# A change to a kernel

A Trainium2 kernel in Tile. Each change is traced through the code before it is run; then its result is given, and at the end why.

## The reference

~~~python
import numpy as np
import jax
import jax.numpy as jnp
def _softmax(x, axis=-1):
    return jax.nn.softmax(x, axis=axis)
def _gelu(x):
    return jax.nn.gelu(x, approximate=True)
def _silu(x):
    return jax.nn.silu(x)
def _sigmoid(x):
    return jax.nn.sigmoid(x)
def _layernorm(x, axis=-1, eps=1e-05):
    m = jnp.mean(x, axis=axis, keepdims=True)
    v = jnp.var(x, axis=axis, keepdims=True)
    return (x - m) / jnp.sqrt(v + eps)
def _scatter_add(tgt, idx, src, axis=0):
    return tgt.at[idx].add(src)
def _segment_sum(src, seg, n):
    return jax.ops.segment_sum(src, seg, n)
kernel_name = 'mk_cond_seq_d2_seqx_r4_95e627'
def setup_inputs(seed: int=0):
    np.random.seed(seed)
    _w = jnp.asarray
    def _rec_inputs():
        import jax
        import jax.numpy as jnp
        _rk = jax.random.key(seed)
        x = 1.648e-05 + 1 * jax.random.normal(jax.random.fold_in(_rk, 1), (4, 512, 288), jnp.float32)
        _lenS = 512 - jax.random.randint(jax.random.fold_in(_rk, 7), (4,), 0, max(1, 512 // 4) + 1, jnp.int32)
        _lenS2 = 512 - jax.random.randint(jax.random.fold_in(_rk, 8), (4,), 0, max(1, 512 // 4) + 1, jnp.int32)
        cond_1152 = 0.00914911 + 1.00357 * jax.random.normal(jax.random.fold_in(_rk, 11), (4, 288), jnp.float32)
        return (x, cond_1152)
    x, cond_1152 = _rec_inputs()
    def _L0_cond_setup():
        import jax, jax.numpy as jnp
        import numpy as np
        NUM_HEADS = 16
        NUM_EXPERTS = 4
        TOP_K = 2
        LN_EPS = 1e-06
        def _ln(h):
            mu = jnp.mean(h, axis=-1, keepdims=True)
            var = jnp.var(h, axis=-1, keepdims=True)
            return (h - mu) * jax.lax.rsqrt(var + LN_EPS)
        def _modulate(h, shift, scale):
            return h * (1.0 + scale[:, None, :]) + shift[:, None, :]
        key = jax.random.key(seed)
        ks = jax.random.split(key, 12)
        B, N, C = (8, 256, 288)
        H = 4 * C
        E = NUM_EXPERTS
        s = 0.02
        return {'x': jax.random.normal(ks[0], (B, N, C), jnp.float32), 'c': jax.random.normal(ks[1], (B, C), jnp.float32), 'w_adaln': jax.random.normal(ks[2], (C, 6 * C), jnp.float32) * s, 'b_adaln': jnp.zeros((6 * C,), jnp.float32), 'w_qkv': jax.random.normal(ks[3], (C, 3 * C), jnp.float32) * s, 'b_qkv': jnp.zeros((3 * C,), jnp.float32), 'w_proj': jax.random.normal(ks[4], (C, C), jnp.float32) * s, 'b_proj': jnp.zeros((C,), jnp.float32), 'w_gate': jax.random.normal(ks[5], (C, E), jnp.float32) * s, 'w1': jax.random.normal(ks[6], (E, C, H), jnp.float32) * s, 'b1': jnp.zeros((E, H), jnp.float32), 'w2': jax.random.normal(ks[7], (E, H, C), jnp.float32) * s, 'b2': jnp.zeros((E, C), jnp.float32)}
    _L0_cond_all = _L0_cond_setup()
    _L0_cond_in = {k: v for k, v in _L0_cond_all.items() if k in ('w_adaln', 'b_adaln', 'w_qkv', 'b_qkv', 'w_proj', 'b_proj', 'w_gate', 'w1', 'b1', 'w2', 'b2')}
    del _L0_cond_all
    def _L1_cond_setup():
        import jax, jax.numpy as jnp
        import numpy as np
        from jax.scipy.linalg import expm
        N, D, COND_DIM = (288, 64, 288)
        B, T = (16, 256)
        def _rotation(cond, W, b):
            v = jax.nn.silu(cond) @ W.T + b
            iu, ju = jnp.triu_indices(D, k=1)
            A = jnp.zeros((cond.shape[0], D, D), dtype=v.dtype)
            A = A.at[:, iu, ju].set(v).at[:, ju, iu].set(-v)
            return expm(A)
        key = jax.random.key(seed)
        k1, k2, k3, k4, k5 = jax.random.split(key, 5)
        x = jax.random.normal(k1, (B, T, N), dtype=jnp.float32)
        cond = jax.random.normal(k2, (B, COND_DIM), dtype=jnp.float32)
        P = jax.random.normal(k3, (N, D), dtype=jnp.float32)
        n_skew = D * (D - 1) // 2
        bound = 1.0 / np.sqrt(COND_DIM)
        W = jax.random.uniform(k4, (n_skew, COND_DIM), minval=-bound, maxval=bound, dtype=jnp.float32)
        b = jax.random.uniform(k5, (n_skew,), minval=-bound, maxval=bound, dtype=jnp.float32)
        return {'x': x, 'cond': cond, 'P': P, 'W': W, 'b': b}
    _L1_cond_all = _L1_cond_setup()
    _L1_cond_in = {k: v for k, v in _L1_cond_all.items() if k in ('P', 'W', 'b')}
    del _L1_cond_all
    return {'x': x, 'cond_1152': cond_1152, 'L0_cond_w_adaln': _L0_cond_in['w_adaln'], 'L0_cond_b_adaln': _L0_cond_in['b_adaln'], 'L0_cond_w_qkv': _L0_cond_in['w_qkv'], 'L0_cond_b_qkv': _L0_cond_in['b_qkv'], 'L0_cond_w_proj': _L0_cond_in['w_proj'], 'L0_cond_b_proj': _L0_cond_in['b_proj'], 'L0_cond_w_gate': _L0_cond_in['w_gate'], 'L0_cond_w1': _L0_cond_in['w1'], 'L0_cond_b1': _L0_cond_in['b1'], 'L0_cond_w2': _L0_cond_in['w2'], 'L0_cond_b2': _L0_cond_in['b2'], 'L1_cond_P': _L1_cond_in['P'], 'L1_cond_W': _L1_cond_in['W'], 'L1_cond_b': _L1_cond_in['b']}
def reference(x, cond_1152, L0_cond_w_adaln, L0_cond_b_adaln, L0_cond_w_qkv, L0_cond_b_qkv, L0_cond_w_proj, L0_cond_b_proj, L0_cond_w_gate, L0_cond_w1, L0_cond_b1, L0_cond_w2, L0_cond_b2, L1_cond_P, L1_cond_W, L1_cond_b):
    import jax
    import jax.numpy as jnp
    def _L0_cond_ref(x, c, w_adaln, b_adaln, w_qkv, b_qkv, w_proj, b_proj, w_gate, w1, b1, w2, b2):
        import jax, jax.numpy as jnp
        import numpy as np
        NUM_HEADS = 16
        NUM_EXPERTS = 4
        TOP_K = 2
        LN_EPS = 1e-06
        def _ln(h):
            mu = jnp.mean(h, axis=-1, keepdims=True)
            var = jnp.var(h, axis=-1, keepdims=True)
            return (h - mu) * jax.lax.rsqrt(var + LN_EPS)
        def _modulate(h, shift, scale):
            return h * (1.0 + scale[:, None, :]) + shift[:, None, :]
        B, N, C = x.shape
        nh = NUM_HEADS
        hd = C // nh
        mod = jax.nn.silu(c) @ w_adaln + b_adaln
        sh_msa, sc_msa, g_msa, sh_mlp, sc_mlp, g_mlp = jnp.split(mod, 6, axis=-1)
        h = _modulate(_ln(x), sh_msa, sc_msa)
        qkv = (h @ w_qkv + b_qkv).reshape(B, N, 3, nh, hd).transpose(2, 0, 3, 1, 4)
        q, k, v = (qkv[0], qkv[1], qkv[2])
        attn = jax.nn.softmax(jnp.einsum('bhqd,bhkd->bhqk', q, k) * hd ** (-0.5), axis=-1)
        o = jnp.einsum('bhqk,bhkd->bhqd', attn, v).transpose(0, 2, 1, 3).reshape(B, N, C)
        o = o @ w_proj + b_proj
        x = x + g_msa[:, None, :] * o
        xn = _modulate(_ln(x), sh_mlp, sc_mlp)
        xf = xn.reshape(-1, C)
        gate_logits = xf @ w_gate
        topk_logits, topk_idx = jax.lax.top_k(gate_logits, TOP_K)
        gates = jax.nn.softmax(topk_logits, axis=-1)
        cw = jnp.sum(jax.nn.one_hot(topk_idx, NUM_EXPERTS, dtype=xf.dtype) * gates[..., None], axis=1)
        hmid = jax.nn.gelu(jnp.einsum('tc,ech->eth', xf, w1) + b1[:, None, :], approximate=True)
        eo = jnp.einsum('eth,ehc->etc', hmid, w2) + b2[:, None, :]
        moe = jnp.einsum('te,etc->tc', cw, eo).reshape(B, N, C)
        return x + g_mlp[:, None, :] * moe
    def _L1_cond_ref(x, cond, P, W, b):
        import jax, jax.numpy as jnp
        import numpy as np
        from jax.scipy.linalg import expm
        N, D, COND_DIM = (288, 64, 288)
        B, T = (16, 256)
        def _rotation(cond, W, b):
            v = jax.nn.silu(cond) @ W.T + b
            iu, ju = jnp.triu_indices(D, k=1)
            A = jnp.zeros((cond.shape[0], D, D), dtype=v.dtype)
            A = A.at[:, iu, ju].set(v).at[:, ju, iu].set(-v)
            return expm(A)
        U, _ = jnp.linalg.qr(P)
        R = _rotation(cond, W, b)
        z = jnp.einsum('btn,nd->btd', x, U)
        z_rot = jnp.einsum('btd,bde->bte', z, R)
        x_rot = x + jnp.einsum('btd,nd->btn', z_rot - z, U)
        return x_rot
    x = _L0_cond_ref(x, cond_1152, L0_cond_w_adaln, L0_cond_b_adaln, L0_cond_w_qkv, L0_cond_b_qkv, L0_cond_w_proj, L0_cond_b_proj, L0_cond_w_gate, L0_cond_w1, L0_cond_b1, L0_cond_w2, L0_cond_b2)
    x = _L1_cond_ref(x, cond_1152, L1_cond_P, L1_cond_W, L1_cond_b)
    return x
~~~

## The kernel

This version passes the check below. Parts that the changes do not touch are left out, as marked.

~~~python
import math
from contextlib import ExitStack
import concourse.bass as bass
import concourse.tile as tile
from concourse import mybir
from concourse.bass import ds, ts
from concourse.masks import make_identity
from concourse._compat import with_exitstack
F32 = mybir.dt.float32
I32 = mybir.dt.int32
AF = mybir.ActivationFunctionType
ALU = mybir.AluOpType
AX = mybir.AxisListType
PSUM = bass.MemoryType.PSUM
DRAM = bass.MemoryType.DRAM
P = 128
HD = 18
HQ = 32
# ... lines 19 to 22 left out
HALVES = 2
CAPS = (640, 576, 576, 512)
FIRST = (0, 640, 1216, 1792)
SLOTS = 2304
ROW = 288 + 2 * 4
# ... lines 28 to 65 left out
):
    nc = tc.nc
    B, N, C = x.shape
    CC = C // 3
    NK = 3
    NT = N // P
    TT = B * NT
    NG = w_qk.shape[2] // P
    NH = NG * 4
    E, _, H = w1.shape
    NF = H // P
# ... lines 77 to 79 left out
    const = ctx.enter_context(tc.tile_pool(name="const", bufs=1))
    big = ctx.enter_context(tc.tile_pool(name="big", bufs=1))
# ... lines 82 to 85 left out
    nc.gpsimd.affine_select(
# ... lines 87 to 90 left out
        base=-HD,
        pattern=[[-HQ, 4], [0, HQ]],
        channel_multiplier=1,
# ... lines 94 to 99 left out
    xs = big.tile([P, TT, C], F32, name="xs")
# ... lines 101 to 136 left out
    with tc.tile_pool(name="ada", bufs=1) as ada, tc.tile_pool(
# ... lines 138 to 183 left out
    with tc.tile_pool(name="skew", bufs=1, side="right") as skew, tc.tile_pool(
# ... lines 185 to 204 left out
        at = 0
# ... lines 206 to 217 left out
    with ExitStack() as s1:
# ... lines 219 to 221 left out
        small = s1.enter_context(tc.tile_pool(name="small", bufs=4))
# ... lines 223 to 417 left out
        def route(b):
# ... lines 419 to 448 left out
            m2, k2 = top(2)
# ... lines 450 to 464 left out
        NN = B * NG
# ... lines 466 to 488 left out
    with ExitStack() as s2:
        rot = s2.enter_context(tc.tile_pool(name="rot", bufs=1))
        rs2 = s2.enter_context(tc.tile_pool(name="rs2", bufs=2))
        hp = s2.enter_context(tc.tile_pool(name="hp", bufs=2))
        accp = s2.enter_context(tc.tile_pool(name="accp", bufs=1))
        fin = s2.enter_context(tc.tile_pool(name="fin", bufs=1))
        dram = s2.enter_context(tc.tile_pool(name="dram", bufs=1, space=DRAM))
# ... lines 496 to 515 left out
        half = rot.tile([D, 1], F32, name="half")
# ... lines 517 to 617 left out
        for k in range(SQUARINGS):
# ... lines 619 to 626 left out
            for i in range(2):
                nc.vector.copy_predicated(
                    XY[:, i],
                    need[:, k, :].bitcast(I32).unsqueeze(2).to_broadcast([D, B, D]),
# ... lines 631 to 653 left out
        acc = accp.tile([P, TT, C], F32, name="acc")
        for b in range(B):
# ... lines 656 to 658 left out
            cwT = fin.tile([E, N], F32, tag="cwT", name=f"cwT{b}")
# ... lines 660 to 664 left out
        def expert(e, b):
            w1s, w2s = weights[e], weights2[e]
            hm = hp.tile([P, NF, N], F32, tag="hm", name=f"hm{e}{b}")
            for f in range(NF):
# ... lines 669 to 677 left out
                nc.scalar.activation(
                    hm[:, f, :], ph, AF.Gelu_apprx_tanh, bias=b1s[:, e, f : f + 1]
                )
            for t in range(NT):
                po = ps_o.tile([P, C], F32, tag="o", name=f"pe{e}{b}{t}")
                for f in range(NF):
                    nc.tensor.matmul(
                        po,
                        hm[:, f, ts(t, P)],
# ... lines 687 to 699 left out
        def finish(b):
            for t in range(NT):
                i = b * NT + t
                nc.vector.tensor_mul(acc[:, i, :], acc[:, i, :], gates[:, 1, b, :])
                nc.vector.tensor_add(xs[:, i, :], xs[:, i, :], acc[:, i, :])
            xT = fin.tile([CC, NK, N], F32, tag="xT", name=f"xT{b}")
            for k in range(NK):
                pt = ps_f.tile([P, N], F32, tag="f", name=f"pxT{b}{k}")
                for t in range(NT):
                    nc.tensor.transpose(
                        pt[:CC, ts(t, P)], xs[:, b * NT + t, ds(k * CC, CC)], ident
# ... lines 711 to 721 left out
            zT = fin.tile([D, N], F32, tag="zT", name=f"zT{b}")
            nc.scalar.copy(zT, pz[:D, :])
            for t in range(NT):
                po = ps_o.tile([P, C], F32, tag="o", name=f"py{b}{t}")
                nc.tensor.matmul(po, zT[:, ts(t, P)], uT, start=True, stop=True)
                nc.vector.tensor_add(
                    xs[:, b * NT + t, :], po, xs[:, b * NT + t, :]
                )
            nc.sync.dma_start(
                out=out[b].rearrange("(t p) c -> p t c", p=P),
                in_=xs[:, b * NT : (b + 1) * NT, :],
# ... lines 733 to 766 left out
):
    nc = tc.nc
    B, N, C = x.shape
    CC = C // 3
    NK = 3
    NT = N // P
    TT = B * NT
    NG = w_qk.shape[2] // P
    NH = NG * 4
    E, _, H = w1.shape
    NF = H // P
# ... lines 778 to 791 left out
    const = ctx.enter_context(tc.tile_pool(name="const", bufs=1))
    big = ctx.enter_context(tc.tile_pool(name="big", bufs=1))
    ident = const.tile([P, P], F32, name="ident")
    make_identity(nc, ident)
    neghalf = const.tile([P, NT], F32, name="neghalf")
    nc.gpsimd.memset(neghalf, -0.5)
    xs = big.tile([P, TT, C], F32, name="xs")
# ... lines 799 to 801 left out
    UR = big.tile([CC, NK, B, D], F32, name="UR")
    stat = big.tile([P, 2, B * NG], F32, name="stat")
    norms = big.tile([P, BH + 1], F32, name="norms")
    XY = big.tile([2 * D, 2, BH, D], F32, name="XY")
    modT = big.tile([CC, 2, NK, B], F32, name="modT")
    gates = big.tile([P, 2, B, C], F32, name="gates")
# ... lines 808 to 814 stand in the diff
    b1r = const.tile([P, HALVES, E, NF], F32, name="b1r")
    numbers, wxs = {}, []
    def expert_weights(i):
        w1s = wxs[0].tile([P, 2, H], F32, tag="w1s", name=f"w1s{i}")
        w1r = wxs[0].tile([P, NF // 2 + 1, P], F32, tag="w1r", name=f"w1r{i}")
# ... lines 820 to 827 left out
        w = w1[ds(numbers[i], 1)]
# ... lines 829 to 832 left out
        for g in range(4):
            part = blocks[:, g // 2 :: 2, :]
            nc.sync.dma_start(out=w1r[ts(g, HQ), : part.shape[1], :], in_=part)
        return w1s, w1r
    def expert_weights2(i):
        w2s = hp.tile([P, NF, C], F32, tag="w2s", name=f"w2s{i}", bufs=2)
        nc.sync.dma_start(
            out=w2s,
            in_=w2[ds(numbers[i], 1)].rearrange("o (f p) c -> p (o f) c", p=P),
# ... lines 842 to 852 left out
    small = ctx.enter_context(tc.tile_pool(name="small", bufs=4))
    rot = ctx.enter_context(tc.tile_pool(name="rot", bufs=1))
    rs2 = ctx.enter_context(tc.tile_pool(name="rs2", bufs=2))
    wp = rt.tile([P, NG, C], F32, name="wp")
    with ExitStack() as s1:
# ... lines 858 to 865 left out
        cs = const.tile([CC, NK, B], F32, name="cs")
        nc.sync.dma_start(out=cs, in_=cT)
        for t in range(NT):
            nc.sync.dma_start(out=xs[:, t, :], in_=x[0, ts(t, P), :])
# ... lines 870 to 873 left out
        row01 = const.tile([2 * HQ, C], F32, name="row01")
        nc.vector.memset(row01, 0.0)
        for i in range(2):
            nc.scalar.dma_start(
                out=row01[i * HQ : i * HQ + B, :],
                in_=b_adaln[ds(i * C, C)].partition_broadcast(B),
# ... lines 880 to 884 left out
        scp = const.tile([CC, NK, HQ], F32, name="scp")
# ... lines 886 to 888 left out
        warm = const.tile([1, 1], F32, name="warm")
# ... lines 890 to 921 left out
        def compact(item, copy):
            w = wqk[:CC, :, item, :].rearrange("p k (h d) -> p k h d", d=HD)
            for at, i, h, n in parts_of(item):
                heads = raws[int(h >= HS)].rearrange("p k t (h r) -> p k t h r", r=HQ)
                copy(w[:, :, ds(at, n), :], heads[:, :, i, ds(h - HS * (h >= HS), n), :HD])
            w = wqk[CC : CC + 1, 0, item, :].rearrange("o (h d) -> o h d", d=HD)
            b = braw.rearrange("o (c r t g) -> o t g c r", c=4, t=2, g=NG)
            for at, i, g, c, n in in_groups(item):
                copy(w[:, ds(at, n), :], b[:, i, g, ds(c, n), :HD])
# ... lines 931 to 937 left out
        bp = const.tile([P, C], F32, name="bp")
        wgT = const.tile([CC, NK, E], F32, name="wgT")
        b1s = const.tile([P, E, NF], F32, name="b1s")
        def late_loads():
# ... lines 942 to 944 left out
            for i in range(4):
                nc.sync.dma_start(
                    out=badr[i * HQ : i * HQ + B, :],
                    in_=b_adaln[ds((2 + i) * C, C)].partition_broadcast(B),
# ... lines 949 to 952 left out
            for b in range(1, B):
                nc.sync.dma_start(
                    out=xs[:, b * NT : (b + 1) * NT, :],
# ... lines 956 to 994 left out
        below = const.tile([P, P], F32, name="below")
        nc.gpsimd.memset(below, 1.0)
        nc.gpsimd.affine_select(
# ... lines 998 to 1001 left out
            base=0,
            pattern=[[1, P]],
            channel_multiplier=-1,
        )
        every = const.tile([P, P], F32, name="every")
        nc.gpsimd.memset(every, 1.0)
        behind = const.tile([D, D], F32, name="behind")
        nc.gpsimd.memset(behind, 1.0)
        nc.gpsimd.affine_select(
# ... lines 1011 to 1014 left out
            base=0,
            pattern=[[-1, D]],
            channel_multiplier=1,
        )
        nc.gpsimd.memset(norms, 0.0)
        nextslot = const.tile([P, HALVES, E], F32, name="nextslot")
        lastslot = const.tile([P, HALVES, E], F32, name="lastslot")
        bounds = const.tile([P, 2, E, E], F32, name="bounds")
        expert = const.tile([P, E, E], F32, name="expert")
        ranks = const.tile([P, E, E], F32, name="ranks")
        tie = const.tile([P, E], F32, name="tie")
        for e in range(E):
            nc.gpsimd.memset(bounds[:, 0, :, e : e + 1], float(FIRST[e]))
            nc.gpsimd.memset(bounds[:, 1, :, e : e + 1], float(FIRST[e] + CAPS[e]))
# ... lines 1029 to 1040 stand in the diff
        empty = const.tile([P, ROW], F32, name="empty")
        nc.gpsimd.memset(empty[:, :C], 0.0)
        nc.gpsimd.memset(empty[:, C:], 1.0e6)
        def moments(b, which):
            st = small.tile([P, NT, 6], F32, tag="st", name=f"st{which}{b}")
            mv = small.tile([P, NT, 2], F32, tag="mv", name=f"mv{which}{b}")
            def of(t):
                nc.vector.bn_stats(st[:, t, :], xs[:, b * NT + t, :])
# ... lines 1049 to 1065 left out
        def normalized(b, which, mv, rs):
            xh = rt.tile([P, NT, C], F32, tag="xh", name=f"xh{which}{b}", bufs=2)
            for t in range(NT):
                if (b, which) != (0, 0):
                    nc.scalar.activation(
                        xh[:, t, :],
                        xs[:, b * NT + t, :],
# ... lines 1073 to 1077 left out
                nc.vector.tensor_scalar(
                    xh[:, t, :],
                    xs[:, b * NT + t, :],
# ... lines 1081 to 1086 left out
        def turned_of(b, which, xh, k):
            pt = bank([P, N], f"pt{which}{b}{k}")
            for t in range(NT):
                nc.tensor.transpose(
                    pt[:CC, ts(t, P)], xh[:, t, ds(k * CC, CC)], ident
# ... lines 1092 to 1096 left out
                pt[:CC, :],
                AF.Identity,
                bias=modT[:, 2 * which, k, b : b + 1],
                scale=modT[:, 2 * which + 1, k, b : b + 1],
            )
# ... lines 1102 to 1111 stand in the diff
            rows = small.tile([P, C], F32, tag="og", name="wgrows", bufs=2)[:E]
            wgd = dram.tile([E, C], F32, name="wgd")
            def turn():
                pw = bank([P, N], "pwg")
                for k in range(NK):
# ... lines 1117 to 1128 left out
        def other_modulation():
            rows = ada.tile([P, C], F32, name="modrows")
            mdr = dram.tile([4, B, C], F32, name="mdr")
# ... lines 1132 to 1160 left out
        def skew_matrices(between):
# ... lines 1162 to 1165 left out
            udr = dram.tile([D, B, D], F32, name="udr")
# ... lines 1167 to 1205 left out
            def stores(part):
                for at, (r, to, i, lo, n) in enumerate(runs[part::8]):
                    (nc.sync, nc.gpsimd)[at % 2].dma_start(
                        out=udr[r, :, ds(to, n)],
                        in_=row[i * HQ : i * HQ + B, ds(lo, n)],
# ... lines 1211 to 1233 left out
            return (
# ... lines 1235 to 1239 left out
                + [lambda part=part: stores(part) for part in range(8)]
# ... lines 1241 to 1244 left out
        def rotations():
# ... lines 1246 to 1259 left out
            def norm():
                for k in range(SQUARINGS_FAST):
                    nc.gpsimd.memset(bounds_of[:, k, :], THETA2 * 4.0**k)
                for h in range(2):
                    at = ts(h, D)
                    nc.vector.tensor_copy(
                        I2[at], ident[at, at].unsqueeze(1).to_broadcast([D, BH, D])
# ... lines 1267 to 1278 left out
            def levels():
# ... lines 1280 to 1286 left out
                nc.vector.tensor_tensor(
                    need,
                    norms[:, :BH].unsqueeze(1).to_broadcast([P, SQUARINGS_FAST, BH]),
# ... lines 1290 to 1360 left out
        def triangular():
# ... lines 1362 to 1365 left out
            NN = rot.tile([D, 2, D], F32, name="NN")
# ... lines 1367 to 1485 left out
            def half():
# ... lines 1487 to 1553 left out
        def project(b, part, queue=nc.gpsimd):
# ... lines 1555 to 1611 left out
            heads = range(part * HS, min(part * HS + HS, NH))
            return (
                [
                    Split(lambda i=i: lead(i), lambda led, i=i: product(led, i))
                    for i in range(2 if part < 2 else 1)
# ... lines 1617 to 1638 left out
        def gather(step):
# ... lines 1640 to 1644 left out
            for c in range(4):
                nc.tensor.matmul(
                    avs[n][ts(c, HQ), :],
                    vts[b % 2][:, t, ds((4 * g + c) * (HD + 1), HQ)],
# ... lines 1649 to 1652 left out
        def normalize(n):
# ... lines 1654 to 1656 left out
            rdr = dram.tile([4, N], F32, name=f"rdr{n}")
# ... lines 1658 to 1682 left out
        def residual(b):
            gb = small.tile([P, C], F32, tag="gb", name=f"gb{b}", bufs=2)
            nc.gpsimd.tensor_tensor(gb, gates[:, 0, b, :], bp, ALU.mult)
            for t in range(NT):
                xt = xs[:, b * NT + t, :]
# ... lines 1688 to 1693 left out
        def merge(b):
# ... lines 1695 to 1706 left out
            def tile_of(po, t):
# ... lines 1708 to 1711 left out
                xt = xs[:, b * NT + t, :]
# ... lines 1713 to 1719 left out
        def route(b):
            xr = rt.tile([P, NT, ROW], F32, tag="xr", name=f"xr{b}", bufs=B // HALVES)
# ... lines 1722 to 1739 left out
        scattered = [[] for _ in range(HALVES)]
# ... lines 1741 to 1743 left out
        def choose(b, xr):
            h, b1 = divmod(b, BH)
            tiles = ds(b1 * NT, NT)
            if b1 == 0:
                halves[h] = (
                    small.tile([P, 2, TH, E], F32, tag="kk", name=f"kk{h}", bufs=2),
                    small.tile([P, TH, 2, E], F32, tag="raw", name=f"raw{h}", bufs=2),
                    small.tile([P, TH, E], F32, tag="both", name=f"both{h}", bufs=2),
# ... lines 1752 to 1754 left out
            kk, raw, both, sums, xrs = halves[h]
            xrs.append(xr)
            k1, k2 = kk[:, 0, tiles, :], kk[:, 1, tiles, :]
# ... lines 1758 to 1771 left out
            def weights_of():
                def top(i, eq):
                    m = small.tile([P, NT], F32, tag=f"m{i}", name=f"m{i}{b}")
                    nc.vector.tensor_reduce(m, lg, AX.X, ALU.max)
                    nc.vector.tensor_tensor(
                        eq, lg, m.unsqueeze(2).to_broadcast([P, NT, E]), ALU.is_equal
# ... lines 1778 to 1781 left out
                    nc.vector.tensor_tensor(
                        eq, eq, first.unsqueeze(2).to_broadcast([P, NT, E]), ALU.is_equal
# ... lines 1784 to 1787 left out
                m2 = top(2, k2)
                g2 = small.tile([P, NT], F32, tag="g2", name=f"g2{b}")
                nc.vector.tensor_sub(g2, m2, m1)
                kept.append(g2)
            def ratio():
                nc.scalar.activation(kept[0], kept[0], AF.Exp)
            def choices():
                nc.vector.tensor_add(both[:, tiles, :], k1, k2)
                if b1 == 0:
# ... lines 1797 to 1807 stand in the diff
                g1 = small.tile([P, NT], F32, tag="g1", name=f"g1{b}")
                nc.vector.tensor_scalar_add(g1, g2, 1.0)
                nc.vector.reciprocal(g1, g1)
                nc.vector.tensor_mul(g2, g2, g1)
                kg = small.tile([P, NT, E], F32, tag="kg", name=f"kg{b}")
                cb = raw[:, tiles, 0, :]
                nc.vector.tensor_tensor(
                    cb, k1, g1.unsqueeze(2).to_broadcast([P, NT, E]), ALU.mult
                )
                nc.vector.tensor_tensor(
                    kg, k2, g2.unsqueeze(2).to_broadcast([P, NT, E]), ALU.mult
                )
                nc.vector.tensor_add(cb, cb, kg)
            def ranks_of():
                pc = bank([P, N], f"pc{h}")
                pn = pc[:, TH * E : (TH + 1) * E]
                nc.tensor.matmul(
                    pc[:, : TH * E],
                    below,
                    both.rearrange("p t e -> p (t e)"),
# ... lines 1828 to 1849 left out
                nc.vector.tensor_tensor(
                    more,
                    size.unsqueeze(1).to_broadcast([P, E, E]),
                    size.unsqueeze(2).to_broadcast([P, E, E]),
# ... lines 1854 to 1857 left out
                nc.vector.tensor_tensor(
                    has, ranks, size.unsqueeze(1).to_broadcast([P, E, E]), ALU.is_equal
# ... lines 1860 to 1863 left out
                for half in range(2):
                    part = ts(half, P // 2)
                    nc.vector.tensor_copy(
                        number[part, E : E + 1], number[part, half + 1 : half + 2]
# ... lines 1868 to 1870 left out
                nc.vector.tensor_tensor(
                    ends_,
                    bounds,
                    has.rearrange("p r e -> p e r").unsqueeze(1).to_broadcast([P, 2, E, E]),
# ... lines 1875 to 1881 left out
            def by_rank():
                has = kept[2]
                of = small.tile([P, TH * 2, E, E], F32, tag="of", name=f"of{h}", bufs=1)
                nc.vector.tensor_tensor(
                    of,
                    raw.rearrange("p t k e -> p (t k) e")
                    .unsqueeze(2)
                    .to_broadcast([P, TH * 2, E, E]),
                    has.unsqueeze(1).to_broadcast([P, TH * 2, E, E]),
                    ALU.mult,
                )
                for i, xr_ in enumerate(xrs):
                    nc.vector.tensor_reduce(
                        xr_[:, :, C:],
                        of[:, ds(i * NT * 2, NT * 2)].rearrange(
# ... lines 1897 to 1902 left out
                nc.vector.tensor_tensor(
                    bias,
                    b1s.rearrange("p e f -> p f e")
                    .unsqueeze(1)
                    .to_broadcast([P, E, NF, E]),
                    has.unsqueeze(2).to_broadcast([P, E, NF, E]),
# ... lines 1909 to 1911 left out
            def slots_of():
                pos, _, firsts = kept[1:]
                pos = pos[:, :TH, :]
                def all_(m):
                    return m.unsqueeze(1).to_broadcast([P, TH, E])
# ... lines 1917 to 1924 left out
                nc.vector.tensor_tensor(
                    over, kk, pos.unsqueeze(1).to_broadcast([P, 2, TH, E]), ALU.mult
# ... lines 1927 to 1929 left out
                where = small.tile([P, 2, TH], I32, tag="where", name=f"where{h}", bufs=2)
                nc.vector.tensor_copy(where, idx)
                def scatter(t, i):
                    made = nc.gpsimd.indirect_dma_start(
                        out=slots[h],
                        out_offset=bass.IndirectOffsetOnAxis(
                            ap=where[:, i, t : t + 1], axis=0
                        ),
                        in_=xrs[t // NT][:, t % NT, :],
                        in_offset=None,
                        bounds_check=SLOTS - 1,
                        oob_is_err=False,
# ... lines 1942 to 1970 left out
        NN = B * NG
# ... lines 1972 to 1992 left out
        ST = CAPS[0] // P
        NB = 2
        XROW = ROW - C + 3 * P
        TILES = (5, 5, 4, 4)
        LOADED = (0, CAPS[0], FIRST[2] + 64, FIRST[3])
        def load_slots(i, pool, tag, bufs, queue=nc.sync):
# ... lines 1999 to 2001 left out
            xg = pool.tile([P, ST, XROW], F32, tag=tag, name=f"xg{i}", bufs=bufs)
            rows = slots[h][ds(LOADED[r], n * P), :].rearrange("(t p) c -> p t c", p=P)
            made = [queue.dma_start(out=xg[:, :n, : 2 * P], in_=rows[:, :, : 2 * P])]
            for g in range(4):
                made.append(
                    queue.dma_start(
                        out=xg[:, :n, ds(2 * P + g * HQ, HQ)], in_=rows[:, :, 2 * P : C]
                    )
                )
            made.append(queue.dma_start(out=xg[:, :n, 3 * P :], in_=rows[:, :, C:]))
# ... lines 2012 to 2018 left out
                        ),
                        reason="rows of every scatter",
                    )
            return xg
        def take_slots(i, xg):
# ... lines 2024 to 2030 stand in the diff
                shared[h] = (
                    wxs[0].tile([P, NK, 64], F32, tag="xgS", name=f"xgS{h}"),
# ... lines 2033 to 2045 stand in the diff
                if r == 2:
                    nc.scalar.copy(xgT[:, :, :64], shared[h][0])
            def transpose(t):
                pt = bank([P, NK, P], f"pt{i}{t}")
                for k in range(NK):
                    nc.tensor.transpose(pt[:, k, :], xg[:, t, ts(k, P)], ident)
                nc.scalar.copy(xgT[:, :, ds(t * P + (64 if r == 2 else 0), P)], pt)
# ... lines 2053 to 2067 left out
        def prefetch():
            wxs.append(
                ctx.enter_context(tc.tile_pool(name="wx", bufs=1, side="right"))
# ... lines 2071 to 2080 left out
        PAIRS = NN * NT // 2
        HALF = NG * NT // 2
        plan = [{slot: [] for slot in "asb"} for _ in range(PAIRS)]
# ... lines 2084 to 2107 left out
        for b in range(B):
# ... lines 2109 to 2139 left out
            for g in range(NG):
                n = NG * b + g
                also_at = at + 2 * g + 2
                if also_at < PAIRS:
# ... lines 2144 to 2171 left out
        for pair in range(PAIRS):
# ... lines 2173 to 2187 left out
            if pair + 1 < PAIRS - HALF + 2:
# ... lines 2189 to 2194 left out
            for _ in range({0: 2, 1: 3, 2: 4}.get(pair - (PAIRS - HALF), 5)):
# ... lines 2196 to 2200 left out
    with ExitStack() as s2:
# ... lines 2202 to 2208 left out
        hp = s2.enter_context(tc.tile_pool(name="hp", bufs=2))
        fin = s2.enter_context(tc.tile_pool(name="fin", bufs=1))
        weights2 = [expert_weights2(0)]
        def second_bias(i, at):
            b2s = hp.tile([P, C], F32, tag="b2s", name=f"b2s{i}{at}", bufs=2)
            nc.gpsimd.indirect_dma_start(
                out=b2s,
                out_offset=None,
                in_=b2,
                in_offset=bass.IndirectOffsetOnAxis(
                    ap=brow[i // E][:, at : at + 1], axis=0
                ),
                bounds_check=E - 1,
                oob_is_err=False,
# ... lines 2223 to 2239 left out
        def hidden(i):
# ... lines 2241 to 2244 left out
            hm = hp.tile([P, NF, CAPS[0]], F32, tag="hm", name=f"hm{i}", bufs=1)
            for f0 in range(0, NF, 2):
# ... lines 2247 to 2271 left out
                for m, ph in enumerate(phs):
                    f = f0 + m
                    nc.scalar.activation(
                        hm[:, f, : CAPS[r]].rearrange("p (j s) -> p j s", j=NB),
# ... lines 2276 to 2280 left out
            hms[i] = hm
            if r == 1:
                nc.gpsimd.tensor_copy(shared[h][1], hm[:, :, 4 * P : CAPS[1]])
        def outputs(i):
            h, r = divmod(i, E)
            hm, w2s = hms[i], weights2[i]
            weight, place, _ = taken[i]
            b2s = second[i][0]
            tiles = [
                (t, weight, place, b2s, [(hm[:, :, ds(t * P + (64 if r == 2 else 0), P)], w2s)])
                for t in range(5 if r == 0 else 4)
            ]
            if r == 2:
                was = taken[i - 1]
                tiles.append(
                    (
# ... lines 2297 to 2300 left out
                        [(shared[h][1], weights2[i - 1]), (hm[:, :, :64], w2s)],
                    )
                )
            for t, weight, place, b2s, parts in tiles:
                po = bank_pair(f"pe{i}{t}")[:, 0, :C]
                rows = P // len(parts)
                for f in range(NF):
                    for m, (slots_, w) in enumerate(parts):
# ... lines 2309 to 2315 left out
                g = weight[:, t : t + 1]
                gb2 = hp.tile([P, C], F32, tag="gb2", name=f"gb2{i}{t}")
                nc.scalar.activation(gb2, b2s, AF.Copy, scale=g)
                y = hp.tile([P, C], F32, tag="y", name=f"y{i}{t}", bufs=3)
                if i + 1 == HALVES * E:
                    nc.vector.scalar_tensor_tensor(y, po, g, gb2, ALU.mult, ALU.add)
# ... lines 2322 to 2337 stand in the diff
            st = {}
            late = []
            @staticmethod
            def load(i):
                h, r = divmod(i, Finish.PAIRS)
# ... lines 2343 to 2358 stand in the diff
            @staticmethod
# ... lines 2360 to 2368 stand in the diff
            @staticmethod
            def turn(i):
                xT = fin.tile([CC, NK, 2, P], F32, tag="xT", name=f"xT{i}", bufs=2)
                for j in range(2):
                    pt = bank([P, NK, P], f"pxT{i}{j}")
                    for k in range(NK):
                        nc.tensor.transpose(
                            pt[:CC, k, :], xs[:, 2 * i + j, ds(k * CC, CC)], ident
                        )
                    nc.scalar.copy(xT[:, :, j, :], pt[:CC])
                Finish.st[i] = xT
            @staticmethod
            def project_(i):
                pz = bank([P, P], f"pz{i}")
                for k in range(NK):
                    for j in range(2):
                        nc.tensor.matmul(
                            pz[ts(j, D), :],
                            UR[:, k, 2 * i // NT, :],
                            Finish.st[i][:, k, j, :],
# ... lines 2389 to 2391 left out
                zT = fin.tile([P, P], F32, tag="zT", name=f"zT{i}", bufs=2)
                nc.scalar.copy(zT, pz)
                Finish.st[i] = zT
            @staticmethod
            def store(i):
                py = bank_pair(f"py{i}")
                for j in range(2):
                    nc.tensor.matmul(
                        py[:, j, :C],
                        Finish.st[i][ts(j, D), :],
# ... lines 2402 to 2405 left out
                xi = xs[:, ts(i, 2), :]
                nc.vector.tensor_add(xi, py[:, :, :C], xi)
                b, t = divmod(2 * i, NT)
                nc.sync.dma_start(
                    out=out[b, ds(t * P, 2 * P), :].rearrange("(t p) c -> p t c", p=P),
                    in_=xi,
                )
        def all_fit():
            fit = fin.tile([P, 2, B * NG], F32, name="fit")
            for i, limit in enumerate((1.0e30, 1.0e20)):
                nc.vector.tensor_scalar(fit[:, i, :], stat[:, i, :], limit, None, ALU.is_lt)
            fits = fin.tile([P, 3], F32, name="fits")
# ... lines 2418 to 2420 left out
            room = fin.tile([P, HALVES, E], F32, name="room")
# ... lines 2422 to 2430 left out
            small_ = fin.tile([P, BH + 1], F32, name="small_")
# ... lines 2432 to 2441 left out
            nc.vector.tensor_scalar(
                flag,
                pf[:1, :1],
                float(P * (2 * B * NG + HALVES * E + BH + 1)) - 0.5,
# ... lines 2446 to 2449 left out
        PAIRS = Finish.PAIRS
        def early(n):
            if n < PAIRS:
                Finish.load(n)
            if n:
                Finish.add(n - 1)
# ... lines 2456 to 2481 left out
        earlies = [lambda n=n: early(n) for n in range(PAIRS + 1)]
        ends = [both_(*x) for x in zip(basis, earlies)] + basis[len(earlies) :]
        ends += [None, all_fit, subspace] + [None] * 4
        steps = HALVES * (E * NF + SLOTS // P)
        rest += [None] * (steps - len(rest) - len(ends)) + ends
        for i in range(HALVES * E):
            r = i % E
            second[i] = [second_bias(i, at) for at in ((r, E) if r == 2 else (r,))]
            for m, _ in enumerate(hidden(i)):
                if m == 1 and i + 1 < HALVES * E:
                    xg = load_slots(i + 1, hp, "xg", 1)
# ... lines 2493 to 2495 left out
            if i + 1 < HALVES * E:
                weights.append(expert_weights(i + 1))
                take, *takes = take_slots(i + 1, xg)
                take()
            for m, _ in enumerate(outputs(i)):
                if i + 1 < HALVES * E:
# ... lines 2502 to 2507 left out
            if i + 1 < HALVES * E:
# ... lines 2509 to 2512 left out
        for i in range(PAIRS, 2 * PAIRS):
            Finish.load(i)
        for n in range(2 * PAIRS + 2):
            if n > 1:
                Finish.store(n - 2)
            if PAIRS <= n + 2 < 2 * PAIRS:
                Finish.add(n + 2)
            if 0 < n <= 2 * PAIRS:
                Finish.project_(n - 1)
            if n < 2 * PAIRS:
                Finish.turn(n)
def kernel_body(tc, *args):
    nc = tc.nc
    with tc.tile_pool(name="flagp", bufs=1) as flagp:
        flag = flagp.tile([1, 1], I32, name="flag")
# ... lines 2528 to 2551 left out
    C = 288
# ... lines 2553 to 2600 left out
~~~

## The check

Each version is built for the chip and then run in the instruction-level simulator with its race detector on. The run must end, and the outputs must be finite and agree with the reference within bounds. A version can fail by a data race, a semaphore race, a deadlock, NaN or inf, wrong values, a read of memory that it has not written, or a refusal by the build. The simulator fills memory that was never written with NaN and refuses most reads of bytes that still belong to an earlier tile. Tile gives a tile its slot at its first write; tiles of one tag take their slots in the order in which the code first writes them, while other ready work may be reordered; a deadlock over slots is found when the kernel is built. The race detector takes semaphore waits and drains, with what follows from them, as order. Queue order serves between TensorE's matmuls and transposes, except in the row-tile case below; on another engine it does not order a compute instruction's write after an earlier compute instruction's read, whatever the distance. It also counts as data races, when nothing orders them, two engines on one PSUM bank and 32-partition quadrant, reads included; two matmuls from different row tiles of one tiling mode into one bank and quadrant; and two Pool instructions in which different Q7 cores both read or both write the same 16 partitions, the cores being counted from each operand's start partition. A wait on an engine's compute instruction covers its earlier compute instructions. Most reads of SBUF or PSUM bytes last written under another tensor's name are refused, padding included.

## Change 1, to the kernel above

~~~diff
--- before.py
+++ after.py
@@ -808,7 +808,7 @@
     dram = ctx.enter_context(tc.tile_pool(name="dram", bufs=1, space=DRAM))
     slots = [dram.tile([SLOTS, ROW], F32, name=f"slots{h}") for h in range(HALVES)]
     chosen = [
-        dram.tile([B * N // HALVES * 2, C], F32, name=f"chosen{h}")
+        dram.tile([B * N // HALVES, C], F32, name=f"chosen{h}")
         for h in range(HALVES)
     ]
     brow = [const.tile([P, E + 1], I32, name=f"brow{h}") for h in range(HALVES)]
@@ -1029,12 +1029,12 @@
             nc.gpsimd.memset(expert[:, :, e : e + 1], float(e))
             nc.gpsimd.memset(ranks[:, e, :], float(e))
             nc.gpsimd.memset(tie[:, e : e + 1], float(E - 1 - e))
-        token2i = const.tile([P, TT // HALVES], I32, name="token2i")
+        tokeni = const.tile([P, TT // HALVES], I32, name="tokeni")
         nc.gpsimd.iota(
-            token2i, pattern=[[2 * P, TT // HALVES]], base=0, channel_multiplier=2
+            tokeni, pattern=[[P, TT // HALVES]], base=0, channel_multiplier=1
         )
-        token2 = const.tile([P, TT // HALVES], F32, name="token2")
-        nc.gpsimd.tensor_copy(token2, token2i)
+        token = const.tile([P, TT // HALVES], F32, name="token")
+        nc.gpsimd.tensor_copy(token, tokeni)
         rank = const.tile([P, NT, E], F32, name="rank")
         for e in range(E):
             nc.gpsimd.memset(rank[:, :, e : e + 1], float(E - e))
@@ -1102,10 +1102,16 @@
         def clear_slots():
             def clear(h, i):
                 nc.gpsimd.dma_start(out=slots[h][ts(i, P), :], in_=empty)
+            def clear_sums(h, i):
+                nc.gpsimd.dma_start(out=chosen[h][ts(i, P), :], in_=empty[:, :C])
             return [
                 lambda h=h, i=i: clear(h, i)
                 for h in range(HALVES)
                 for i in range(SLOTS // P)
+            ] + [
+                lambda h=h, i=i: clear_sums(h, i)
+                for h in range(HALVES)
+                for i in range(B * N // HALVES // P)
             ]
         wg = rt.tile([P, E, C], F32, name="wg")
         def gate_vectors():
@@ -1797,11 +1803,9 @@
                     nc.vector.memset(sums[:, 0, :], 0.0)
                 for t in range(b1 * NT, (b1 + 1) * NT):
                     nc.vector.tensor_add(sums[:, t + 1, :], sums[:, t, :], both[:, t, :])
-                nc.vector.tensor_tensor(
+                nc.vector.tensor_copy(
                     raw[:, tiles, 1, :],
-                    k2,
-                    token2[:, tiles].unsqueeze(2).to_broadcast([P, NT, E]),
-                    ALU.add,
+                    token[:, tiles].unsqueeze(2).to_broadcast([P, NT, E]),
                 )
             def gates_of():
                 g2 = kept[0]
@@ -2024,7 +2028,7 @@
             h, r = divmod(i, E)
             n = TILES[r]
             weight = small.tile([P, ST], F32, tag="weight", name=f"weight{i}")
-            place = small.tile([P, ST], I32, tag="place", name=f"place{i}")
+            place = small.tile([P, ST + 1], I32, tag="place", name=f"place{i}")
             xgT = wxs[0].tile([P, NK, CAPS[0]], F32, tag="xgT", name=f"xgT{i}")
             taken[i] = (weight, place, xgT)
             if r == 1:
@@ -2033,13 +2037,16 @@
                     wxs[0].tile([P, NF, 64], F32, tag="hmS", name=f"hmS{h}"),
                 )
             def ends():
+                if r == 1:
+                    nc.gpsimd.memset(place[:, n - 1 : n + 1], 1000000)
                 for to, at in ((weight, 3 * P), (place, 3 * P + E)):
                     if r == 1:
                         nc.scalar.copy(to[:, : n - 1], xg[:, : n - 1, at + r])
                         for half in range(2):
                             part = ts(half, P // 2)
+                            col = n - 1 + half * (to is place)
                             nc.scalar.copy(
-                                to[part, n - 1 : n], xg[part, n - 1, at + r + half : at + r + half + 1]
+                                to[part, col : col + 1], xg[part, n - 1, at + r + half : at + r + half + 1]
                             )
                     else:
                         nc.scalar.copy(to[:, :n], xg[:, :n, at + r])
@@ -2322,16 +2329,18 @@
                 else:
                     nc.scalar.activation(y, po, AF.Copy, scale=g)
                     nc.gpsimd.tensor_tensor(y, y, gb2, ALU.add)
-                nc.gpsimd.indirect_dma_start(
-                    out=chosen[h],
-                    out_offset=bass.IndirectOffsetOnAxis(
-                        ap=place[:, t : t + 1], axis=0
-                    ),
-                    in_=y,
-                    in_offset=None,
-                    bounds_check=B * N // HALVES * 2 - 1,
-                    oob_is_err=False,
-                )
+                for m in range(len(parts)):
+                    nc.gpsimd.indirect_dma_start(
+                        out=chosen[h],
+                        out_offset=bass.IndirectOffsetOnAxis(
+                            ap=place[:, t + m : t + m + 1], axis=0
+                        ),
+                        in_=y,
+                        in_offset=None,
+                        bounds_check=B * N // HALVES - 1,
+                        oob_is_err=False,
+                        compute_op=ALU.add,
+                    )
                 yield
         class Finish:
             PAIRS = TT // HALVES // 2
@@ -2343,16 +2352,16 @@
                 if h:
                     if not r:
                         Finish.late.append(
-                            hp.tile([P, Finish.PAIRS, 2, 2, C], F32, tag="hm", name="ycl", bufs=1)
+                            hp.tile([P, Finish.PAIRS, 2, C], F32, tag="hm", name="ycl", bufs=1)
                         )
                     yc = Finish.late[0][:, r]
                 else:
-                    yc = fin.tile([P, 2, 2, C], F32, tag="yc", name=f"yc{i}", bufs=2)
+                    yc = fin.tile([P, 2, C], F32, tag="yc", name=f"yc{i}", bufs=2)
                 for j, n in ((0, 1), (1, 1)) if i == Finish.PAIRS else ((0, 2),):
                     nc.sync.dma_start(
                         out=yc[:, ds(j, n)],
-                        in_=chosen[h][ds((2 * r + j) * 2 * P, n * 2 * P), :].rearrange(
-                            "(t p j) c -> p t j c", p=P, j=2
+                        in_=chosen[h][ds((2 * r + j) * P, n * P), :].rearrange(
+                            "(t p) c -> p t c", p=P
                         ),
                     )
                 Finish.st[i] = yc
@@ -2360,9 +2369,7 @@
             def add(i):
                 yc = Finish.st[i]
                 for j, n in ((0, 1), (1, 1)) if i == Finish.PAIRS else ((0, 2),):
-                    m, xi = yc[:, ds(j, n), 0, :], xs[:, ds(2 * i + j, n), :]
-                    both = nc.gpsimd if i > Finish.PAIRS else nc.vector
-                    both.tensor_tensor(m, m, yc[:, ds(j, n), 1, :], ALU.add)
+                    m, xi = yc[:, ds(j, n), :], xs[:, ds(2 * i + j, n), :]
                     g = gates[:, 1, 2 * i // NT, :].unsqueeze(1).to_broadcast([P, n, C])
                     nc.vector.tensor_mul(m, m, g)
                     nc.vector.tensor_add(xi, xi, m)
~~~

### Trace

1. The diff, in order.
 - `chosen{h}` drops from `B*N//HALVES*2` rows to `B*N//HALVES`, that is 2048 to 1024 with B=4, N=512.
 - `token2i`/`token2` become `tokeni`/`token`, with pattern step P and multiplier 1.
 - `clear_slots` gains `clear_sums` closures.
 - `raw[:, tiles, 1, :]` is a copy of `token`, without `k2`.
 - `place` grows from 5 to 6 int32 columns, with a Pool memset when r is 1, and the second half goes to another column.
 - The scatter of `y` becomes one or two accumulating indirect DMAs.
 - `ycl` and `yc` lose a dimension.
 - `Finish.load` and `add` drop the j pairing and the add of the two rows.

2. Row numbers. TT = 4*4 = 16, so `token` is [128, 8]. The entry for partition p, tile t is 128t + p. The first column gives 0..127, a middle one (t=4) 512..639, the last 896..1023. The table has rows 0..1023 and `bounds_check=B * N // HALVES - 1` is 1023. The old row was 2(128t+p) plus the choice, so both choices of a token now share one row. Values stay under 2^24 and are exact in F32 on Pool and Vector. Who writes `token` before its read? `nc.gpsimd.tensor_copy(token, tokeni)`, under that name. The printed lines show no other reader of `token2`; the omitted lines cannot be searched.

3. The copy into `raw`. Its output is [P, NT=4, E=4], and its source is `token[:, tiles]`, [P,4], made [P,4,1] and broadcast to [P,4,4]. Shapes agree, both in SBUF. Every entry of `raw[:, tiles, 1, :]` is still written before `by_rank` multiplies it by `has` and reduces. With one expert per rank, `has` selects one entry and the result is the token number. Dropping `k2` loses only the choice bit, which nothing needs once the rows are summed.

4. The base of each sum. Does an accumulate meet bytes never written? `clear_sums` writes `chosen[h][ts(i, P), :]` for i in `range(B * N // HALVES // P)` = 0..7: rows 0..127 first, 512..639 at i=4, 896..1023 last. Both halves together are 16 DMAs, all 1024 rows covered each. The source `empty[:, :C]` is [128,288], set by `nc.gpsimd.memset(empty[:, :C], 0.0)`; the 1.0e6 columns start at C and stay out. The list grows from 36 closures to 52. The lines that place them in the schedule are left out, so how the list is consumed is not shown. The new closures come after the old ones, so the slot clears keep their position at the head. The function lives in the first stage, before any `outputs(i)`.

5. Repeated rows in one DMA. The Trainium skill's DMA page says destination indices must be unique in one accumulate, since duplicates keep only one addend. A tile of one expert holds each token at most once, because the two choices are different experts. Empty slots carry 1.0e6, beyond 1023, and are dropped with `oob_is_err=False`. The mixed tile is the dangerous one: 64 slots of rank 1 and 64 of rank 2 can hold the same token in both halves. It needs its own look.

6. The mixed tile. For r=1, n=5. The memset covers `place[:, 4:6]` on all 128 partitions with 1000000. Half 0: col = 4, partitions 0..63. Half 1 for `place`: col = 4+1 = 5, partitions 64..127. For `weight`, `to is place` is False and both halves go to column 4, as `g = weight[:, t : t + 1]` needs. In `outputs(2)` the last tile has two parts. Its t is on an omitted line; the tile is rank 1's fifth, so t=4 fits. DMA m=0 reads column 4: rank 1 tokens and 64 out-of-range values. DMA m=1 reads column 5: the reverse. Each DMA then has unique valid rows, and each row of `y` is sent exactly once. Columns 4 and 5 are inside the six-column tile.

7. Other `place` columns. r=0 writes 0..4 and reads 0..4 with m=0 only. r=1 writes 0..3 by copies, and its own `range(4)` reads 0..3. r=2 and r=3 write 0..3 and read 0..3. Column 5 is read only where it is memset, so no unwritten index is used. The memset and the Scalar copies overlap, on different engines, in one tile; dependency tracking puts a wait between them. Partition 64 is an existing start in the same copies. The tile grows by 4 bytes per partition.

8. Order of accumulates. The skill's DMA page warns that an accumulate beside another access of the same bytes loses updates unless the completion semaphore is waited for, and the queue does not order them. Is there such a wait? Every scatter names `out=chosen[h]`, a pool tile whole, and no printed line removes an edge. The tile layer tracks write after write on tile accesses, so accumulate k+1 waits for k, and the first waits for the clears. The manual edges with `reason="rows of every scatter"` concern `slots` and raise the question whether an indirect write is tracked over all rows. `Finish.load` reads distant row ranges of `chosen` in the passing kernel, with no manual edge printed in `load`. Those reads need to be ordered after every scatter, which points to whole-tile tracking for this buffer. The `slots` edges may make up for something in the left-out lines behind `scatter`, which cannot be settled here.

9. Operand legality. The accumulate is issued from gpsimd, the path the skill allows for accumulating DMAs. Source and destination are both F32, so no cast and no low precision. `y` is [128,288]; its second reader at m=1 is another tracked read before the `bufs=3` rotation reuses it.

10. Readback. PAIRS = 16/2/2 = 4. For r=0, j=0, n=2: rows 0..255. For r=2: rows 512..767. For r=3: rows 768..1023. The i = 4 case loads two single blocks, 0..127 and 128..255. Rearranged "(t p) c -> p t c" the source is [128, n, 288], equal to `yc[:, ds(j, n)]`. Row 128t+p lands on partition p, as `xs` holds it.

11. The add. `m = yc[:, ds(j, n), :]` is [P,n,C], and `g` and `xi` have that shape. The removed tensor_tensor took no wait anyone else relied on: the multiply now follows the load directly. `ycl` under tag "hm" takes 4*2*288 = 2304 floats against 9*640 = 5760 for `hm`, so it fits, and all read parts are loaded first. The value is clear 0 + first + second, the same sum as before up to fp32 order.

12. Weighing. No certain fault appears. The riskiest new access is the pair of read-modify-writes on `chosen[h]`, closed by tracking of the whole tile in `out=chosen[h]`; the duplicate hazard is closed by `col = n - 1 + half * (to is place)`. What remains open is the unseen consumer of the longer clear list and how indirect accumulates are tracked. If either fails, a data race or an unwritten read would come first. The forecast is a pass.

Verdict before the run: it passes the check (chance of passing: 70 in 100).

### Result

The version passed the check. It also gave the right result on a Trainium2 chip.

## Why change 1 passed

A near version produced NaN or inf:

~~~text
NonfiniteError: chosen0_87 has 147456 nan elements, 100%
~~~

From that version to this one (the hunks that bear on the fault; 6 others are left out):

~~~diff
--- before.py
+++ after.py
@@ -1103,8 +1103,14 @@
             def clear(h, i):
                 nc.gpsimd.dma_start(out=slots[h][ts(i, P), :], in_=empty)
+            def clear_sums(h, i):
+                nc.gpsimd.dma_start(out=chosen[h][ts(i, P), :], in_=empty[:, :C])
             return [
                 lambda h=h, i=i: clear(h, i)
                 for h in range(HALVES)
                 for i in range(SLOTS // P)
+            ] + [
+                lambda h=h, i=i: clear_sums(h, i)
+                for h in range(HALVES)
+                for i in range(B * N // HALVES // P)
             ]
         wg = rt.tile([P, E, C], F32, name="wg")
@@ -2039,6 +2045,7 @@
                         for half in range(2):
                             part = ts(half, P // 2)
+                            col = n - 1 + half * (to is place)
                             nc.scalar.copy(
-                                to[part, n - 1 : n], xg[part, n - 1, at + r + half : at + r + half + 1]
+                                to[part, col : col + 1], xg[part, n - 1, at + r + half : at + r + half + 1]
                             )
                     else:
@@ -2323,15 +2330,16 @@
                     nc.scalar.activation(y, po, AF.Copy, scale=g)
                     nc.gpsimd.tensor_tensor(y, y, gb2, ALU.add)
-                nc.gpsimd.indirect_dma_start(
-                    out=chosen[h],
-                    out_offset=bass.IndirectOffsetOnAxis(
-                        ap=place[:, t : t + 1], axis=0
-                    ),
-                    in_=y,
-                    in_offset=None,
-                    bounds_check=B * N // HALVES * 2 - 1,
-                    oob_is_err=False,
-                    compute_op=ALU.add,
-                )
+                for m in range(len(parts)):
+                    nc.gpsimd.indirect_dma_start(
+                        out=chosen[h],
+                        out_offset=bass.IndirectOffsetOnAxis(
+                            ap=place[:, t + m : t + m + 1], axis=0
+                        ),
+                        in_=y,
+                        in_offset=None,
+                        bounds_check=B * N // HALVES - 1,
+                        oob_is_err=False,
+                        compute_op=ALU.add,
+                    )
                 yield
         class Finish:
@@ -2345,14 +2353,14 @@
                     if not r:
                         Finish.late.append(
-                            hp.tile([P, Finish.PAIRS, 2, 2, C], F32, tag="hm", name="ycl", bufs=1)
+                            hp.tile([P, Finish.PAIRS, 2, C], F32, tag="hm", name="ycl", bufs=1)
                         )
                     yc = Finish.late[0][:, r]
                 else:
-                    yc = fin.tile([P, 2, 2, C], F32, tag="yc", name=f"yc{i}", bufs=2)
+                    yc = fin.tile([P, 2, C], F32, tag="yc", name=f"yc{i}", bufs=2)
                 for j, n in ((0, 1), (1, 1)) if i == Finish.PAIRS else ((0, 2),):
                     nc.sync.dma_start(
                         out=yc[:, ds(j, n)],
-                        in_=chosen[h][ds((2 * r + j) * 2 * P, n * 2 * P), :].rearrange(
-                            "(t p j) c -> p t j c", p=P, j=2
+                        in_=chosen[h][ds((2 * r + j) * P, n * P), :].rearrange(
+                            "(t p) c -> p t c", p=P
                         ),
                     )
~~~

The easiest break is an accumulate onto DRAM that nothing wrote. With `compute_op=ALU.add` the scatter reads its destination, so `chosen[h]` needs a base. `clear_sums` supplies it: `nc.gpsimd.dma_start(out=chosen[h][ts(i, P), :], in_=empty[:, :C])` for 8 blocks of 128 rows in each half, all 1024 rows, with zeros.

The near version already accumulates but has no such clear. Memory never written holds NaN, and NaN plus a value stays NaN. Its message, `chosen0_87 has 147456 nan elements, 100%`, fits: its `Finish.load` with n=2 reads 512 rows of 288, which is 147456. That this load was the access is likely, since the message names only the tensor. The simulator's fill rule and the message decide the case.

The smaller table also needs unique indices within each DMA, a Trainium skill rule for accumulates. The mixed tile could hold one token in both partition halves. `col = n - 1 + half * (to is place)` puts the halves in columns 4 and 5, the memset leaves 1000000 elsewhere, and `bounds_check=B * N // HALVES - 1` drops those. The near version lacks that split too, but its bounds check still allows two rows per token and it already failed with NaN, so the run does not test the split.

The trace in hindsight. Steps 4 to 6 decided it: zeros under all 1024 rows of each half, then unique valid rows per DMA. The counts hold: 36 closures become 52, `ycl` has 2304 floats against 5760 for `hm`, and the readback covers rows 0..1023. Four steps leaned on left-out lines: 2 on there being no other reader of `token2`, 4 on how the clear list is consumed, 6 on t=4 for the mixed tile, 8 on how indirect accumulates are tracked. The simulator pass settles for its check that the clears come first and the accumulates are ordered. The chip's right result agrees with that, though it proves no ordering on every run.

To carry over. When a scatter that overwrites becomes one that accumulates, check that every destination row read later is first written with zeros, and that no valid index repeats within one DMA, above all in a tile that mixes two experts.
